# A change to a kernel

A Trainium2 kernel in raw Bass. Each change is traced through the code before it is run; then its result is given, and at the end why.

## The inputs

From the reference program:

~~~python
kernel_name = 'mk_gnn_ffn_d1_gnn_r32_29fac0'
~~~

The reference program's inputs, by name, type and shape:

~~~text
x: float32 [3125, 256]
src: int32 [50000]
dst: int32 [50000]
edge_weight: float32 [50000]
L0_gnn_W: float32 [256, 256]
L0_gnn_b: float32 [256]
L0_ffn_sW1: float32 [256, 256]
L0_ffn_sb1: float32 [256]
L0_ffn_sW2: float32 [256, 128]
L0_ffn_sb2: float32 [128]
L0_ffn_sW3: float32 [128, 256]
L0_ffn_sb3: float32 [256]
L0_ffn_eW1: float32 [4, 256, 128]
L0_ffn_eb1: float32 [4, 128]
L0_ffn_eW2: float32 [4, 128, 64]
L0_ffn_eb2: float32 [4, 64]
L0_ffn_eW3: float32 [4, 64, 256]
L0_ffn_eb3: float32 [4, 256]
L0_ffn_gW: float32 [256, 4]
L0_ffn_gb: float32 [4]
~~~

## The kernel

This version passes the check below. Parts that the changes do not touch are left out, as marked.

~~~python
from collections import namedtuple
from contextlib import ExitStack
import concourse.bass as bass
from concourse import mybir
P = 128
F32 = mybir.dt.float32
I32 = mybir.dt.int32
ALU = mybir.AluOpType
ACT = mybir.ActivationFunctionType
AX_X = mybir.AxisListType.X
LN_EPS = 1e-5
N_NODES, N_EDGES, D = 3125, 50000, 256
KD = D // P
N_TILES = -(-N_NODES // P)
TAIL = N_NODES - (N_TILES - 1) * P
PAIR = 2 * P
N_CHUNKS = -(-N_EDGES // P)
TAIL_EDGES = N_EDGES - (N_CHUNKS - 1) * P
STEP = 8
COLS = 392
E = 4
H1 = 6
GEN = 4
MARGIN = 28
G_TILES = 18
G_NODES = G_TILES * P
G_CHUNKS = -(-(G_NODES + MARGIN) // STEP)
SLOT = 32
TRIPLE = 3
BATCH = 12
QUADS = 3
N_BATCHES = -(-G_CHUNKS // BATCH)
BASES = 4 * N_BATCHES
BELOW = MARGIN
REACH = STEP * (BATCH - 1) + 2 * MARGIN + STEP
RAW_BATCHES = 3
RING = 3
KEEP = 6
ROW_SLOTS = RING * BATCH
WIN = 5
HI = N_TILES
GROUP = 4
BLOCK = 16
STEPS_A, STEPS_B, LOOK = 7, 8, 12
THRESH = STEPS_A * STEPS_B
PADDED = 408
FAR = 1.0e6
Unit = namedtuple("Unit", "kind i tile T tok")
GATHERED = [Unit("G", i, 2 * i, 2, PAIR) for i in range(8)]
GATHERED += [Unit("G", 8 + i, 16 + i, 1, P) for i in range(2)]
DENSE = [Unit("D", 0, 18, 2, PAIR), Unit("D", 1, 20, 2, PAIR), Unit("D", 2, 22, 1, P),
         Unit("D", 3, 23, 2, P + TAIL)]
WINDOWS = [-(-u.tok // WIN) for u in DENSE]
REC0 = [sum(WINDOWS[:v]) for v in range(len(DENSE))]
N_WINDOWS = sum(WINDOWS)
assert N_EDGES == N_NODES * P // STEP and max(WINDOWS) < THRESH
def chunk_at(b, pos):
    order = [TRIPLE * g + i for i in range(TRIPLE) for g in range(4)]
    order = [j for j in order if b * BATCH + j < G_CHUNKS]
    return order[pos]
def batch_size(b):
    return min(BATCH, G_CHUNKS - b * BATCH)
def quad(b, i):
    return [(pos, chunk_at(b, pos)) for pos in range(batch_size(b)) if chunk_at(b, pos) % TRIPLE == i]
def batches_of(u):
    lo, hi = u.tile * P, u.tile * P + u.tok
    step = STEP * BATCH
    return [b for b in range(N_BATCHES) if step * b - BELOW < hi and step * b - BELOW + REACH > lo]
def users_of(b):
    return [u for u in GATHERED if b in batches_of(u)]
GROUPS = [(v, g) for v in range(len(DENSE)) for g in range(-(-WINDOWS[v] // GROUP))]
BLOCKS = [(v, t0, min(BLOCK, WINDOWS[v] - t0)) for v in range(len(DENSE))
          for t0 in range(0, WINDOWS[v], BLOCK)]
def block_of(v, g):
    return BLOCKS.index((v, g * GROUP // BLOCK * BLOCK, min(BLOCK, WINDOWS[v] - g * GROUP // BLOCK * BLOCK)))
def schedule():
    orders = {n: [] for n in ("pe", "act", "dve")}
    done, units = {}, []
    now, clock, gather = 42.0, 2.0, {}
    quads = [(b, i) for b in range(N_BATCHES) for i in range(QUADS)]
    for b, i in quads:
        if (b, i) == (RAW_BATCHES, 0):
            clock = 48.0
        clock += 1.25 * len(quad(b, i))
# ... lines 85 to 89 left out
    names = ("lin", "turn", "l1a", "l1b", "l1c", "l2", "tgt", "spr", "l3")
    waiting = {"G": list(GATHERED), "D": list(DENSE)}
    open_units, merged = [], []
    def put(engine, at, *item):
        orders[engine].append((at, len(orders[engine]), item))
    def after(item, plus=0.0):
        return done[item] + plus if item in done else 1e9
    def quad_ready(b, i):
        t = gather[b, i]
        if i == 0 and b > 0:
            t = max(t, after(("quad", b - 1, QUADS - 1), 0.9))
        if i == 0 and b >= KEEP:
            t = max([t] + [after(("merge", u)) for u in users_of(b - KEEP)])
        return t
    def data_ready(u):
        if u.kind == "G":
            return after(("quad", batches_of(u)[-1], QUADS - 1), 0.9)
        return after(("mult", u.i, HI - 1), 0.9)
    def start_ready(u):
        t = data_ready(u)
        return max(t, after(("lin", units[-1]), 0.8)) if units else t
    def step_ready(name, u):
        q = units.index(u)
        before = units[q - 1] if q else None
        def free(step, plus):
            return after((step, before), plus) if before else 0.0
# ... lines 116 to 119 left out
                "l1c": lambda: after(("l1a", u), 1.0),
                "l2": lambda: after(("l1c", u), 1.0),
                "tgt": lambda: after(("l1a", u), 5.0),
                "spr": lambda: max(after(("tgt", u), 0.6), free("l3", 0.8)),
                "l3": lambda: max(after(("spr", u), 1.0), after(("l2", u), 1.9))}[name]()
    def piece_ready(item):
        if item[0] == "build":
            k = item[1]
            v, g = GROUPS[k]
            t = 27.0 + 1.1 * (REC0[v] + g // 4 * BLOCK + BLOCK)
            t = max(t, after(("build", k - 1), 1.6)) if k else t
            return max(t, after(("mult", v - 1, HI - 1))) if v and g == 0 else t
        _, v, h = item
        if h:
            return 0.0
        t = after(("build", max(k for k, (w, g) in enumerate(GROUPS) if w == v)), 1.0)
        return max(t, after(("lin", DENSE[v - 1]))) if v else t
    def cost(item):
        name = item[0]
        if name in ("quad", "build"):
            return 0.5 if name == "quad" else 0.95
        u = DENSE[item[1]] if name == "mult" else item[1]
        half = u.tok / PAIR
        return {"mult": 0.86 * half, "merge": 0.5 * len(batches_of(u)), "lin": 1.72 * half,
                "turn": 0.44 * half, "l1a": 2.2 * half, "l1b": 1.75 * half, "l1c": 1.75 * half,
                "l2": 1.9 * half, "tgt": 0.25, "spr": 0.86 * half, "l3": 3.2 * half}[name]
    while quads or pieces or open_units or waiting["G"] or waiting["D"]:
        ready = []
# ... lines 148 to 151 left out
        if len(open_units) < 2:
            for u in [waiting[kind][0] for kind in "DG" if waiting[kind]]:
                ready.append((start_ready(u), 1, ("merge" if u.kind == "G" else "lin", u)))
        if pieces:
            ready.append((piece_ready(pieces[0]), 9, pieces[0]))
        now = max(now, min(r[0] for r in ready))
        _, _, item = min((r for r in ready if r[0] <= now), key=lambda r: (r[1], r[0]))
# ... lines 159 to 163 left out
        elif of not in units:
            units.append(of)
            waiting[of.kind].pop(0)
            open_units.append((of, list(names if name == "merge" else names[1:])))
        else:
# ... lines 169 to 222 left out
ORDER, UNITS = schedule()
class WorkingSet:
    pass
def build(nc, x, src, src_tail, dst, dst_tail, nxt, nxt_tail, wgt, wgt_tail, rec, gnn_wt, gnn_b, sw1,
          ew1, b1, sw2, ew2, b2, sw3, ew3, b3, gate_w, gate_b, out, force_general=False):
    table = nc.dram_tensor("normalised_rows", [N_NODES, D], F32)
    assert UNITS[0].tok == PAIR and len(UNITS) == len(GATHERED) + len(DENSE)
    with ExitStack() as ctx:
        def sb(name, shape, dt=F32):
            return ctx.enter_context(nc.sbuf_tensor(name, shape, dt))
        def bank(name):
            return ctx.enter_context(nc.psum_tensor(name, [P, 512], F32))
        def sem(name):
            return ctx.enter_context(nc.semaphore(name))
# ... lines 237 to 263 left out
        thresholds = sb("thresholds", [P, THRESH])
        smaller_n = sb("smaller_n", [P, len(DENSE), THRESH])
        begin_f = sb("begin_f", [P, len(DENSE), THRESH])
        begin_d = sb("begin_d", [P, THRESH])
        begin_i = sb("begin_i", [P, len(DENSE), THRESH], I32)
        rows = sb("rows", [P, ROW_SLOTS, D])
        select = sb("select", [P, RING, BATCH, SLOT])
        windows = sb("windows", [P, KEEP, D])
        place = sb("place", [P, KEEP, REACH])
        records = sb("records", [P, N_WINDOWS, 3], I32)
        hi_i = sb("hi_i", [P, N_WINDOWS], I32)
        lo_i = sb("lo_i", [P, N_WINDOWS], I32)
        hi_f = sb("hi_f", [P, N_WINDOWS])
        lo_f = sb("lo_f", [P, N_WINDOWS])
        wn_f = sb("wn_f", [P, N_WINDOWS])
        low_1h = sb("low_1h", [P, RING, GROUP, P])
        high_1h = sb("high_1h", [P, RING, GROUP, HI])
        node_1h = sb("node_1h", [P, RING, GROUP, WIN])
        high_node = sb("high_node", [P, RING, GROUP, HI, WIN])
# ... lines 283 to 291 left out
        before = sb("before", [P, E, E])
# ... lines 293 to 300 left out
        b2_sb = sb("b2_sb", [P, 3])
        sw3_sb = sb("sw3_sb", [P, D])
        ew3_sb = sb("ew3_sb", [P, 2, D])
        b3_sb = sb("b3_sb", [E + 1, D])
        gate_w_sb = sb("gate_w_sb", [P, KD, E])
        gate_b_sb = sb("gate_b_sb", [P, E])
        sums = [sb(f"sums{k}", [P, KD, PAIR]) for k in range(2)]
        u = WorkingSet()
        u.x1 = [sb(f"x1_{k}", [P, 2, D]) for k in range(2)]
        u.stats = sb("stats", [P, 2, 6])
        u.mv = sb("mv", [P, 2, 2])
        u.std = sb("std", [P, 2])
        u.rstd = sb("rstd", [P, 2])
        u.xn = sb("xn", [P, 2, D])
        u.xt = sb("xt", [P, KD, PAIR])
        u.logit = sb("logit", [P, 2, E])
        u.top = sb("top", [P, 2])
        u.low = sb("low", [P, 2, E])
        u.ex = sb("ex", [P, 2, E])
        u.total = sb("total", [P, 2])
        u.inv = sb("inv", [P, 2])
        u.gate = sb("gate", [P, 2, E])
# ... lines 323 to 344 left out
        agg_ps = ctx.enter_context(nc.psum_tensor("agg_ps", [P, KD, 512], F32))
# ... lines 346 to 349 left out
        def by_half(t):
            return t[:, :].rearrange("p (k n) -> p k n", k=2)
        LG = 0
        MT = P
# ... lines 354 to 400 left out
        s_records = [sem(f"s_records{i}") for i in range(len(BLOCKS))]
        s_split = sem("s_split")
        s_parts = sem("s_parts")
        s_node_hit = sem("s_node_hit")
        s_node_1h = sem("s_node_1h")
        s_onehot = sem("s_onehot")
        s_built = sem("s_built")
        s_build_copied = sem("s_build_copied")
        s_multiplied = sem("s_multiplied")
        s_copied = sem("s_copied")
        s_combined = sem("s_combined")
        s_resid = sem("s_resid")
        s_out = sem("s_out")
        steps_of_unit = (
            "lin x1 stats var std rstd xn turned xt logits logit top low ex total inv gate gtop "
            "ahead tied tied_before glow gex order rank kept ktotal kinv mix mix_turned mixt "
            "h1a h1b h1 l2 h2 spread mixed end y").split()
        s = {n: sem("ffn_" + n) for n in steps_of_unit}
        s_l1 = [sem(f"s_l1_{k}") for k in range(3)]
# ... lines 420 to 426 left out
        ACT_TILES = (3, 3, 3, 2, 2, 2, 1)
        ACT_ROWS = 10
        N_LOADS = 13
        block = ctx.enter_context(nc.Block())
        def rows_of(unit):
            return [min(unit.tok - t * P, P) for t in range(unit.T)]
        def stores_of(unit):
            return 1 if unit.tok % P == 0 else 2
        def stores_before(n):
            return sum(stores_of(unit) for unit in UNITS[:n])
        def gathered_before(n):
            return sum(unit.kind == "G" for unit in UNITS[:n])
        def rows_wait(b, i):
            return 16 * sum(len(quad(c, i)) for c in range(b % RING, b + 1, RING))
        @block.sync
        def _(sp):
            sp.dma_start(src_first[:, :], src[:, 0:RAW_BATCHES * BATCH]).then_inc(s_first_src, 16)
            for g, (t0, n) in enumerate(groups):
                if n == 4:
# ... lines 446 to 448 left out
                    if g == 0:
                        sp.dma_start(dst_i[:, 0:N_CHUNKS - 1], dst).then_inc(s_edges, 16)
                    if g == 1:
                        sp.dma_start(w_all[:, 0:N_CHUNKS - 1], wgt).then_inc(s_edges, 16)
                        sp.dma_start(nxt_i[:, 0:N_CHUNKS - 1], nxt).then_inc(s_nxt, 16)
                else:
                    sp.wait_ge(s_pad, 1)
                    sp.dma_start(x_sb[0:TAIL, t0, :], x[t0 * P:N_NODES, :]).then_inc(s_x[g], 16)
            sp.dma_start(src_all[:, 0:N_CHUNKS - 1], src).then_inc(s_src, 16)
            def load(dst_ap, src_ap):
                sp.dma_start(dst_ap, src_ap).then_inc(s_w, 16)
            def load_records(i):
                v, t0, n = BLOCKS[i]
                if t0 == 0:
                    sp.wait_ge(s_begin_i, v + 1)
                with sp.Fori(0, n) as t:
                    at = sp.value_load(begin_i[0:1, v, bass.ds(t + t0, 1)], min_val=0,
                                       max_val=N_EDGES - P)
                    sp.dma_start(records[:, bass.ds(t + (REC0[v] + t0), 1), :].rearrange(
                        "p t c -> p (t c)"), rec[bass.ds(at, P), :]).then_inc(s_records[i], 16)
            def load_weights():
                load(gnn_b_sb[:, :], gnn_b.to_broadcast([P, D]))
                load(gnn_wt_sb[:, :, :], gnn_wt.rearrange("(k p) n -> p k n", p=P))
                load(gate_w_sb[:, :, :], gate_w.rearrange("(k p) n -> p k n", p=P))
                load(gate_b_sb[:, :], gate_b.to_broadcast([P, E]))
                load(sw1_sb[:, :, :], sw1.rearrange("(k p) n -> p k n", p=P))
                load(ew1_sb[:, :, :, :], ew1)
                load(ew2_sb[:, :, :], ew2)
                load(b1_sb[:, :], b1)
                load(sw2_sb[:, :, :], sw2.rearrange("(k p) n -> p k n", p=P))
                load(b2_sb[:, :], b2)
                load(sw3_sb[:, :], sw3)
                load(ew3_sb[:, :, :], ew3)
                load(b3_sb[:, :], b3)
            def store(n):
                unit = UNITS[n]
                sp.wait_ge(s["y"], n + 1)
                whole, at = unit.tok // P, unit.tile * P
                sp.dma_start(out[at:at + whole * P, :].rearrange("(t p) d -> p t d", p=P),
                             u.y[:, 0:whole, :]).then_inc(s_out, 16)
                if whole < unit.T:
                    sp.dma_start(out[N_NODES - TAIL:N_NODES, :],
                                 u.y[0:TAIL, whole, :]).then_inc(s_out, 16)
# ... lines 492 to 499 left out
            for n in range(stored, len(UNITS)):
                store(n)
            sp.wait_ge(s_out, 16 * stores_before(len(UNITS)))
            for i in range(len(BLOCKS)):
                sp.wait_ge(s_records[i], 16 * BLOCKS[i][2])
        @block.gpsimd
        def _(pool):
# ... lines 507 to 560 left out
        def _(act):
# ... lines 562 to 567 left out
            def store_table(g):
                t0, n = groups[g]
                act.wait_ge(s_normed, g + 1)
                act.wait_ge(s_normed_v, min(g + 1, 6))
                if n == 4:
                    act.dma_start(table[t0 * P:(t0 + n) * P, :].rearrange("(t p) d -> p t d", p=P),
                                  xn_all[:, t0:t0 + n, :]).then_inc(s_table, 16)
                else:
                    act.dma_start(table[t0 * P:N_NODES, :], xn_all[0:TAIL, t0, :]).then_inc(s_table, 16)
            def normalise_rows(b):
                c = slice(b * BATCH, (b + 1) * BATCH)
                act.wait_ge(s_row_var, b + 1)
                act.activation(row_std[:, c], row_mv[:, c, 1], ACT.Sqrt,
                               bias=eps[:, :]).then_inc(s_row_std, 1)
                act.wait_ge(s_row_shift, b + 1)
                for j in range(b * BATCH, b * BATCH + ACT_ROWS):
                    last = act.activation(rows[:, j, :], rows[:, j, :], ACT.Identity,
                                          bias=row_shift[:, j:j + 1], scale=row_rstd[:, j:j + 1])
                last.then_inc(s_row_normed, 1)
# ... lines 587 to 601 left out
            def copy_windows(b):
                full = P if batch_size(b) == BATCH else SLOT * len(quad(b, 0))
                act.wait_ge(s_used[b % RING * QUADS + QUADS - 1], b // RING + 1)
                if b >= KEEP:
                    act.wait_ge(s_merged, 1 + max(unit.i for unit in users_of(b - KEEP)))
                act.activation(windows[0:full, b % KEEP, :], window_ps[0:full, 0:D],
                               ACT.Copy).then_inc(s_windows, 1)
            def copy_built(k):
                v, g = GROUPS[k]
                n = min(GROUP, WINDOWS[v] - g * GROUP)
                act.wait_ge(s_built, k + 1)
                if v and g == 0:
                    act.wait_ge(s_multiplied, v)
                at = g * GROUP * WIN
                act.activation(
                    dense[:, :, at:at + n * WIN].rearrange("p h (w n) -> p w h n", n=WIN),
                    build_ps[:, 0:n * HI * WIN].rearrange("p (w h n) -> p w h n", w=n, h=HI),
                    ACT.Copy).then_inc(s_build_copied, 1)
            def copy_sums(n):
                unit = UNITS[n]
                if unit.kind == "G":
                    act.wait_ge(s_merged, unit.i + 1)
                    from_ps = gathered_ps
                else:
                    act.wait_ge(s_multiplied, unit.i + 1)
                    from_ps = dense_ps
                if n >= 2:
                    act.wait_ge(s["lin"], n - 1)
                act.activation(sums[n % 2][:, :, 0:unit.tok], by_half(from_ps)[:, :, 0:unit.tok],
                               ACT.Copy).then_inc(s_copied, 1)
            def deviation(q):
                T, n = UNITS[q].T, q + 1
                act.wait_ge(s["var"], n)
                act.activation(u.std[:, 0:T], u.mv[:, 0:T, 1], ACT.Sqrt,
                               bias=eps[:, :]).then_inc(s["std"], 1)
            def copy_turned(q):
                tok, n = UNITS[q].tok, q + 1
                act.wait_ge(s["turned"], n)
                if q:
                    act.wait_ge(s_l1[2], q)
                act.activation(u.xt[:, :, 0:tok], by_half(u.mid_ps)[:, :, 0:tok],
                               ACT.Copy).then_inc(s["xt"], 1)
            def gates_exp(q):
                T, n = UNITS[q].T, q + 1
                act.wait_ge(s["low"], n)
                act.activation(u.ex[:, 0:T, :], u.low[:, 0:T, :], ACT.Exp).then_inc(s["ex"], 1)
            def weights_exp(q):
                T, n = UNITS[q].T, q + 1
                act.wait_ge(s["glow"], n)
                act.activation(u.gex[:, 0:T, :], u.glow[:, 0:T, :], ACT.Exp).then_inc(s["gex"], 1)
            def relu1(q, k):
                tok, n = UNITS[q].tok, q + 1
                if k == 0 and q:
                    act.wait_ge(s["l2"], q)
                act.wait_ge(s_l1[k], n)
                for m in (2 * k, 2 * k + 1):
                    last = act.activation(u.h1[:, m, 0:tok],
                                          by_half(u.hid_ps[k % 2])[:, m % 2, 0:tok],
                                          ACT.Relu, bias=b1_sb[:, m:m + 1])
                last.then_inc(s[("h1a", "h1b", "h1")[k]], 1)
            def relu2(q):
                tok, n = UNITS[q].tok, q + 1
                act.wait_ge(s["l2"], n)
                if q:
                    act.wait_ge(s["end"], q)
                act.activation(u.h2[:, 0, 0:tok], u.hid_ps[1][:, 0:tok], ACT.Relu,
                               bias=b2_sb[:, 0:1])
                for k in range(2):
                    last = act.activation(u.h2[:, 1 + k, 0:tok],
                                          by_half(u.hid_ps[0])[:, k, 0:tok],
                                          ACT.Relu, bias=b2_sb[:, 1 + k:2 + k])
                last.then_inc(s["h2"], 1)
# ... lines 674 to 706 left out
        def _(pe):
# ... lines 708 to 736 left out
            def merge(n):
# ... lines 738 to 741 left out
                if n:
                    pe.wait_ge(s["x1"], n)
                lo_node = unit.tile * P
                for b in mine:
# ... lines 746 to 756 left out
            def build_group(k):
                v, g = GROUPS[k]
                pe.wait_ge(s_onehot, k + 1)
                if k:
                    pe.wait_ge(s_build_copied, k)
                width = HI * WIN
                for j in range(min(GROUP, WINDOWS[v] - g * GROUP)):
                    last = pe.matmul(build_ps[:, j * width:(j + 1) * width], low_1h[:, k % RING, j, :],
                                     high_node[:, k % RING, j, :, :].rearrange("p h n -> p (h n)"),
                                     start=True, stop=True)
                last.then_inc(s_built, 1)
            def multiply(v, h):
                if h == 0:
                    pe.wait_ge(s_build_copied, sum(w <= v for w, _ in GROUPS))
                    if v:
                        pe.wait_ge(s_copied, UNITS.index(DENSE[v - 1]) + 1)
                tok = DENSE[v].tok
                for k in range(KD):
                    last = pe.matmul(dense_ps[:, k * PAIR:k * PAIR + tok],
                                     xn_all[:, h, k * P:(k + 1) * P], dense[:, h, 0:tok],
                                     start=(h == 0 and k == 0), stop=(h == HI - 1 and k == KD - 1),
                                     skip_group_check=True)
                if h == HI - 1:
                    last.then_inc(s_multiplied, 1)
            def linear(q, ready):
                unit = UNITS[q]
                if q == 0:
                    pe.wait_ge(s_w, 16 * N_LOADS)
                pe.wait_ge(ready, q + 1)
                if q:
                    pe.wait_ge(s["x1"], q)
                for t, r in enumerate(rows_of(unit)):
                    for k in range(KD):
                        last = pe.matmul(gathered_ps[0:r, t * D:(t + 1) * D],
                                         sums[q % 2][:, k, t * P:t * P + r],
                                         gnn_wt_sb[:, k, :], start=(k == 0), stop=(k == KD - 1))
                last.then_inc(s["lin"], 1)
            def turn(q):
                pe.wait_ge(s["xn"], q + 1)
                if q:
                    pe.wait_ge(s["mixt"], q)
                for t in range(UNITS[q].T):
                    for k in range(KD):
                        last = pe.transpose(u.mid_ps[:, k * PAIR + t * P:k * PAIR + (t + 1) * P],
                                            u.xn[:, t, k * P:(k + 1) * P], ident[:, :])
                last.then_inc(s["turned"], 1)
            def logits(q):
                pe.wait_ge(s["xt"], q + 1)
                for t, r in enumerate(rows_of(UNITS[q])):
                    for k in range(KD):
                        last = pe.matmul(u.mid_ps[0:r, LG + t * E:LG + (t + 1) * E],
                                         u.xt[:, k, t * P:t * P + r], gate_w_sb[:, k, :],
                                         start=(k == 0), stop=(k == KD - 1))
                last.then_inc(s["logits"], 1)
            def layer1(q, b):
                tok = UNITS[q].tok
                if b == 2:
                    pe.wait_ge(s["h1a"], q + 1)
                elif q:
                    pe.wait_ge(s["h2"], q)
                for m in (2 * b, 2 * b + 1):
                    for k in range(KD):
                        w = sw1_sb[:, k, m * P:(m + 1) * P] if m < 2 else ew1_sb[:, k, m - 2, :]
                        last = pe.matmul(by_half(u.hid_ps[b % 2])[:, m % 2, 0:tok],
                                         w, u.xt[:, k, 0:tok],
                                         start=(k == 0), stop=(k == KD - 1))
                last.then_inc(s_l1[b], 1)
            def layer2(q):
                tok = UNITS[q].tok
                pe.wait_ge(s["h1"], q + 1)
                for k in range(KD):
                    pe.matmul(u.hid_ps[1][:, 0:tok], sw2_sb[:, k, :], u.h1[:, k, 0:tok],
                              start=(k == 0), stop=(k == KD - 1))
                for e in range(E):
                    low = 64 * (e % 2)
                    last = pe.matmul(by_half(u.hid_ps[0])[low:low + 64, e // 2, 0:tok],
                                     ew2_sb[:, e, :], u.h1[:, 2 + e, 0:tok], start=True, stop=True)
                last.then_inc(s["l2"], 1)
            def turn_gates(q):
                pe.wait_ge(s["mix"], q + 1)
                for t in range(UNITS[q].T):
                    last = pe.transpose(u.mid_ps[0:E + 1, MT + t * P:MT + (t + 1) * P],
                                        u.mix[:, t, :], ident[:, :])
                last.then_inc(s["mix_turned"], 1)
            def spread(q):
                tok = UNITS[q].tok
                pe.wait_ge(s["mixt"], q + 1)
                if q:
                    pe.wait_ge(s["y"], q)
                for k in range(2):
                    last = pe.matmul(by_half(u.tok_ps)[:, k, 0:tok], owner[:, k, :],
                                     u.mix_t[:, 0:tok], start=True, stop=True)
                last.then_inc(s["spread"], 1)
            def layer3(q):
                pe.wait_ge(s["mixed"], q + 1)
                for t, r in enumerate(rows_of(UNITS[q])):
                    o = u.tok_ps[0:r, t * D:(t + 1) * D]
                    c = slice(t * P, t * P + r)
                    pe.matmul(o, u.h2[:, 0, c], sw3_sb[:, :], start=True, stop=False)
                    for k in range(2):
                        pe.matmul(o, u.h2[:, 1 + k, c], ew3_sb[:, k, :], start=False, stop=False)
                    last = pe.matmul(o, u.mix_t[:, c], b3_sb[:, :], start=False, stop=True)
                last.then_inc(s["end"], 1)
            with pe.If(pe.value_load(flag[0:1, 0:1], min_val=0, max_val=1)):
# ... lines 861 to 866 left out
                        pe.wait_ge(s_gen_sel, step)
                        for k in range(KD):
                            for j in range(GEN):
                                last = pe.matmul(agg_ps[:, k, 0:P],
                                                 rows[:, j, k * P:(k + 1) * P],
                                                 gen_select[:, j, :],
                                                 start=(j == 0), stop=(j == GEN - 1))
                        last.then_inc(s_gen_sum, 1)
                for q in range(len(UNITS)):
                    linear(q, s_combined)
                    turn(q)
                    logits(q)
                    layer1(q, 0)
                    layer1(q, 1)
                    layer1(q, 2)
                    layer2(q)
                    turn_gates(q)
                    spread(q)
                    layer3(q)
            with pe.Else():
                for name, what, *more in ORDER["pe"]:
                    q = UNITS.index(what) if what in UNITS else what
                    if name == "quad":
                        select_quad(q, more[0])
                    elif name == "merge":
                        merge(q)
                    elif name == "build":
                        build_group(q)
                    elif name == "mult":
                        multiply(q, more[0])
                    elif name == "lin":
                        linear(q, s_copied)
                    elif name == "turn":
                        turn(q)
                    elif name == "l1a":
                        logits(q)
                        layer1(q, 0)
                    elif name == "l1b":
                        layer1(q, 1)
                    elif name == "l1c":
                        layer1(q, 2)
# ... lines 908 to 916 left out
        def _(dve):
# ... lines 918 to 934 left out
            def statistics(g):
                t0, n = groups[g]
                r = P if n == 4 else TAIL
                dve.wait_ge(s_x[g], 16)
                for t in range(t0, t0 + n):
                    last = dve.bn_stats(stats0[0:r, t, :], x_sb[0:r, t, :])
                last.then_inc(s_stats0, 1)
                dve.wait_ge(s_stats0, g + 1)
                for t in range(t0, t0 + n):
                    last = dve.bn_aggr(mv0[0:r, t, :], stats0[0:r, t, :])
                last.then_inc(s_var0, 1)
            def reciprocals(g):
                t0, n = groups[g]
                r = P if n == 4 else TAIL
                dve.wait_ge(s_std0, g + 1)
                dve.reciprocal(rstd0[0:r, t0:t0 + n], std0[0:r, t0:t0 + n]).then_inc(s_rstd0, 1)
                dve.wait_ge(s_rstd0, g + 1)
                dve.scalar_tensor_tensor(out=shift0[0:r, t0:t0 + n], in0=mv0[0:r, t0:t0 + n, 0],
                                         scalar=-1.0, in1=rstd0[0:r, t0:t0 + n],
                                         op0=ALU.mult, op1=ALU.mult).then_inc(s_shift0, 1)
                for t in range(t0 + ACT_TILES[g], t0 + n):
                    last = dve.tensor_scalar(xn_all[:, t, :], x_sb[:, t, :], mv0[:, t, 0:1],
# ... lines 957 to 959 left out
            def edge_floats():
                dve.wait_ge(s_edges, 16 * 4)
                dve.tensor_copy(dst_f[:, 0:N_CHUNKS], dst_i[:, 0:N_CHUNKS]).then_inc(s_edge, 1)
                dve.wait_ge(s_const, 3)
                dve.tensor_scalar(steps5[:, :], iota[:, 0:THRESH], float(WIN), None,
                                  ALU.mult).then_inc(s_steps5, 1)
            def count_smaller(v):
                first = DENSE[v].tile * P
# ... lines 968 to 1048 left out
            def choose_path():
                dve.wait_ge(s_check, 8)
                dve.tensor_reduce(fault[:, :], faults[:, :], AX_X, ALU.max).then_inc(s_fault, 1)
                dve.wait_ge(s_fault_t, 1)
                dve.tensor_reduce(worst[:, :], u.mid_ps[0:1, 0:P], AX_X, ALU.max).then_inc(s_worst, 1)
                dve.wait_ge(s_worst, 1)
                dve.tensor_scalar(flag[:, :], worst[:, :], -1.0e9 if force_general else 0.25, None,
                                  ALU.is_gt).then_inc(s_flag, 1)
            def row_statistics(b):
                c = slice(b * BATCH, (b + 1) * BATCH)
                for i in range(QUADS):
                    dve.wait_ge(s_rows[b * QUADS + i], rows_wait(b, i))
                    for pos, _ in quad(b, i):
                        j = b * BATCH + pos
                        last = dve.bn_stats(row_stats[:, j, :], rows[:, j, :])
                last.then_inc(s_row_stats, 1)
                dve.wait_ge(s_row_stats, b + 1)
                for j in range(b * BATCH, (b + 1) * BATCH):
                    last = dve.bn_aggr(row_mv[:, j, :], row_stats[:, j, :])
                last.then_inc(s_row_var, 1)
            def row_shifts(b):
                c = slice(b * BATCH, (b + 1) * BATCH)
                dve.wait_ge(s_row_std, b + 1)
                dve.reciprocal(row_rstd[:, c], row_std[:, c]).then_inc(s_row_rstd, 1)
                dve.wait_ge(s_row_rstd, b + 1)
                dve.scalar_tensor_tensor(out=row_shift[:, c], in0=row_mv[:, c, 0], scalar=-1.0,
                                         in1=row_rstd[:, c], op0=ALU.mult,
                                         op1=ALU.mult).then_inc(s_row_shift, 1)
                for j in range(b * BATCH + ACT_ROWS, (b + 1) * BATCH):
                    last = dve.tensor_scalar(rows[:, j, :], rows[:, j, :], row_mv[:, j, 0:1],
                                             row_rstd[:, j:j + 1], ALU.subtract, ALU.mult)
                last.then_inc(s_row_normed_v, 1)
# ... lines 1081 to 1102 left out
            def selectors(b):
# ... lines 1104 to 1114 left out
                dve.tensor_tensor(chosen, chosen, w_all[:, c].unsqueeze(2).to_broadcast(shape),
                                  ALU.mult).then_inc(s_select, 1)
            def placement(b):
                if b >= KEEP:
                    dve.wait_ge(s_merged, 1 + max(unit.i for unit in users_of(b - KEEP)))
                if b == 0:
                    dve.wait_ge(s_posn, 2)
                dve.tensor_scalar(place[:, b % KEEP, :], iota[:, :], posn[:, b:b + 1], None,
                                  ALU.is_equal).then_inc(s_place, 1)
            def split_records(i):
                v, t0, n = BLOCKS[i]
                c = slice(REC0[v] + t0, REC0[v] + t0 + n)
                dve.wait_ge(s_records[i], 16 * n)
                dve.tensor_scalar(hi_i[:, c], records[:, c, 0], 7, None,
                                  ALU.logical_shift_right).then_inc(s_split, 1)
                dve.tensor_scalar(lo_i[:, c], records[:, c, 0], P - 1, None,
                                  ALU.bitwise_and).then_inc(s_split, 1)
                dve.tensor_copy(wn_f[:, c], records[:, c, 1]).then_inc(s_split, 1)
                dve.wait_ge(s_split, 4 * i + 1)
                dve.tensor_copy(hi_f[:, c], hi_i[:, c])
# ... lines 1135 to 1137 left out
                dve.scalar_tensor_tensor(out=wn_f[:, c], in0=wn_f[:, c], scalar=float(DENSE[v].tile * P),
                                         in1=steps5[:, t0:t0 + n], op0=ALU.subtract,
                                         op1=ALU.subtract).then_inc(s_parts, 1)
            def onehots(k):
                v, g = GROUPS[k]
# ... lines 1143 to 1156 left out
                dve.tensor_tensor(node, node, records[:, c, 2].bitcast(F32).unsqueeze(2).to_broadcast(
                    [P, n, WIN]), ALU.mult).then_inc(s_node_1h, 1)
                dve.tensor_tensor(low, iota[:, 0:P].unsqueeze(1).to_broadcast([P, n, P]),
                                  lo_f[:, c].unsqueeze(2).to_broadcast([P, n, P]), ALU.is_equal)
                dve.wait_ge(s_node_1h, k + 1)
                both = [P, n, HI, WIN]
                dve.tensor_tensor(high_node[:, r, 0:n, :, :], high.unsqueeze(3).to_broadcast(both),
                                  node.unsqueeze(2).to_broadcast(both), ALU.mult).then_inc(s_onehot, 1)
            def add_bias(q):
                unit = UNITS[q]
                if q == 0:
                    dve.wait_ge(s_w, 16 * N_LOADS)
                    dve.wait_ge(s_normed, len(groups))
                xq = x_sb[:, unit.tile:unit.tile + unit.T, :]
                dve.tensor_tensor(xq, xq, gnn_b_sb[:, :].unsqueeze(1).to_broadcast([P, unit.T, D]),
                                  ALU.add).then_inc(s_resid, 1)
            def residual(q):
                unit, T, n = UNITS[q], UNITS[q].T, q + 1
                dve.wait_ge(s_resid, n)
                dve.wait_ge(s["lin"], n)
                x1 = u.x1[q % 2]
                dve.tensor_tensor(x1[:, 0:T, :], by_half(gathered_ps)[:, 0:T, :],
                                  x_sb[:, unit.tile:unit.tile + T, :], ALU.add).then_inc(s["x1"], 1)
                dve.wait_ge(s["x1"], n)
                for t in range(T):
                    last = dve.bn_stats(u.stats[:, t, :], x1[:, t, :])
                last.then_inc(s["stats"], 1)
                dve.wait_ge(s["stats"], n)
                for t in range(T):
                    last = dve.bn_aggr(u.mv[:, t, :], u.stats[:, t, :])
                last.then_inc(s["var"], 1)
            def normalise(q):
                T, n, x1 = UNITS[q].T, q + 1, u.x1[q % 2]
                dve.wait_ge(s["std"], n)
                dve.reciprocal(u.rstd[:, 0:T], u.std[:, 0:T]).then_inc(s["rstd"], 1)
                dve.wait_ge(s["rstd"], n)
                if q:
                    dve.wait_ge(s["turned"], q)
                for t in range(T):
                    last = dve.tensor_scalar(u.xn[:, t, :], x1[:, t, :], u.mv[:, t, 0:1],
                                             u.rstd[:, t:t + 1], ALU.subtract, ALU.mult)
                last.then_inc(s["xn"], 1)
            def wide(v, T):
                return v[:, 0:T].unsqueeze(2).to_broadcast([P, T, E])
            def route(q):
                T, n = UNITS[q].T, q + 1
                R = slice(0, P), slice(0, T)
                each = [P, T, E]
                dve.wait_ge(s["logits"], n)
                dve.tensor_tensor(u.logit[R], u.mid_ps[:, LG:LG + T * E].rearrange(
# ... lines 1207 to 1211 left out
                dve.tensor_tensor(u.low[R], u.logit[R], wide(u.top, T),
                                  ALU.subtract).then_inc(s["low"], 1)
            def rank(q):
                T, n = UNITS[q].T, q + 1
                R = slice(0, P), slice(0, T)
# ... lines 1217 to 1219 left out
                dve.wait_ge(s["total"], n)
                dve.reciprocal(u.inv[R], u.total[R]).then_inc(s["inv"], 1)
                dve.wait_ge(s["inv"], n)
                dve.tensor_tensor(u.gate[R], u.ex[R], wide(u.inv, T), ALU.mult).then_inc(s["gate"], 1)
                dve.wait_ge(s["gate"], n)
                dve.tensor_reduce(u.gtop[R], u.gate[R], AX_X, ALU.max).then_inc(s["gtop"], 1)
# ... lines 1226 to 1229 left out
                dve.tensor_tensor(u.glow[R], u.gate[R], wide(u.gtop, T),
                                  ALU.subtract).then_inc(s["glow"], 1)
                dve.tensor_tensor(u.tied[R], b, a, ALU.is_equal).then_inc(s["tied"], 1)
                dve.wait_ge(s["tied"], n)
                dve.tensor_tensor(u.tied[R], u.tied[R],
                                  before[:, :, :].unsqueeze(1).to_broadcast(two),
                                  ALU.mult).then_inc(s["tied_before"], 1)
                dve.wait_ge(s["tied_before"], n)
                dve.tensor_tensor(u.ahead[R], u.ahead[R], u.tied[R],
# ... lines 1239 to 1241 left out
            def mix(q):
                T, n = UNITS[q].T, q + 1
                R = slice(0, P), slice(0, T)
                dve.wait_ge(s["rank"], n)
                dve.wait_ge(s["gex"], n)
                dve.scalar_tensor_tensor(out=u.kept[R], in0=u.rank[R], scalar=1.5, in1=u.gex[R],
                                         op0=ALU.is_lt, op1=ALU.mult).then_inc(s["kept"], 1)
                dve.wait_ge(s["kept"], n)
                dve.tensor_reduce(u.ktotal[R], u.kept[R], AX_X, ALU.add).then_inc(s["ktotal"], 1)
                dve.wait_ge(s["ktotal"], n)
                dve.reciprocal(u.kinv[R], u.ktotal[R]).then_inc(s["kinv"], 1)
                dve.wait_ge(s["kinv"], n)
                if q:
                    dve.wait_ge(s["mix_turned"], q)
                dve.tensor_tensor(u.mix[:, 0:T, 0:E], u.kept[R], wide(u.kinv, T),
                                  ALU.mult).then_inc(s["mix"], 1)
            def keep_turned(q):
                tok = UNITS[q].tok
                dve.wait_ge(s["mix_turned"], q + 1)
                if q:
                    dve.wait_ge(s["end"], q)
                dve.tensor_copy(u.mix_t[:, 0:tok], u.mid_ps[0:E + 1, MT:MT + tok]
                                ).then_inc(s["mixt"], 1)
            def weigh(q):
                tok = UNITS[q].tok
                dve.wait_ge(s["h2"], q + 1)
                dve.wait_ge(s["spread"], q + 1)
                dve.tensor_tensor(u.h2[:, 1:3, 0:tok], u.h2[:, 1:3, 0:tok],
                                  by_half(u.tok_ps)[:, :, 0:tok], ALU.mult).then_inc(s["mixed"], 1)
            def finish(q):
                T = UNITS[q].T
                dve.wait_ge(s["end"], q + 1)
                if q:
                    dve.wait_ge(s_out, 16 * stores_before(q))
                dve.tensor_tensor(u.y[:, 0:T, :], by_half(u.tok_ps)[:, 0:T, :], u.x1[q % 2][:, 0:T, :],
                                  ALU.add).then_inc(s["y"], 1)
            def fetch_sums(q):
                unit = UNITS[q]
                if q >= 2:
                    dve.wait_ge(s["lin"], q - 1)
                at = unit.tile * P
                dve.tensor_copy(sums[q % 2][:, :, 0:unit.tok],
                                agg_all[:, :, at:at + unit.tok]).then_inc(s_combined, 1)
# ... lines 1285 to 1351 left out
def kernel(x, src, dst, edge_weight, L0_gnn_W, L0_gnn_b, L0_ffn_sW1, L0_ffn_sb1, L0_ffn_sW2,
# ... lines 1353 to 1357 left out
    def chunks(a):
        a = np.asarray(a)
        whole = (N_CHUNKS - 1) * P
        return a[:whole].reshape(N_CHUNKS - 1, P).T, a[whole:].reshape(TAIL_EDGES, 1)
    def row(a):
        return np.asarray(a).reshape(1, -1)
    src, dst, edge_weight = np.asarray(src), np.asarray(dst), np.asarray(edge_weight)
    nxt = np.concatenate([dst[1:], dst[-1:]])
    rec = np.stack([src, dst, edge_weight.view(np.int32)], axis=1)
# ... lines 1367 to 1381 left out
    for name, a in zip(names, laid):
        a = np.ascontiguousarray(a)
        arrays[f"in_{name}"] = a
        args.append(nc.dram_tensor(f"in_{name}", a.shape, mybir.dt.from_np(a.dtype),
                                   kind="ExternalInput").ap())
    out = nc.dram_tensor("out", (N_NODES, D), F32, kind="ExternalOutput").ap()
# ... lines 1388 to 1390 left out
~~~

## The check

Each version is built for the chip and then run in the instruction-level simulator with its race detector on. The run must end, and the outputs must be finite and agree with the reference within bounds. A version can fail by a data race, a semaphore race, a deadlock, NaN or inf, wrong values, a read of memory that it has not written, or a refusal by the build. The simulator fills memory that was never written with NaN and refuses most reads of bytes that still belong to an earlier tile.

## Change 1, to the kernel above

~~~diff
--- before.py
+++ after.py
@@ -51,8 +51,9 @@
 DENSE = [Unit("D", 0, 18, 2, PAIR), Unit("D", 1, 20, 2, PAIR), Unit("D", 2, 22, 1, P),
          Unit("D", 3, 23, 2, P + TAIL)]
 WINDOWS = [-(-u.tok // WIN) for u in DENSE]
-REC0 = [sum(WINDOWS[:v]) for v in range(len(DENSE))]
-N_WINDOWS = sum(WINDOWS)
+LOADED = [-(-n // GROUP) * GROUP for n in WINDOWS]
+REC0 = [sum(LOADED[:v]) for v in range(len(DENSE))]
+N_WINDOWS = sum(LOADED)
 assert N_EDGES == N_NODES * P // STEP and max(WINDOWS) < THRESH
 def chunk_at(b, pos):
     order = [TRIPLE * g + i for i in range(TRIPLE) for g in range(4)]
@@ -69,10 +70,10 @@
 def users_of(b):
     return [u for u in GATHERED if b in batches_of(u)]
 GROUPS = [(v, g) for v in range(len(DENSE)) for g in range(-(-WINDOWS[v] // GROUP))]
-BLOCKS = [(v, t0, min(BLOCK, WINDOWS[v] - t0)) for v in range(len(DENSE))
-          for t0 in range(0, WINDOWS[v], BLOCK)]
+BLOCKS = [(v, t0, min(BLOCK, LOADED[v] - t0)) for v in range(len(DENSE))
+          for t0 in range(0, LOADED[v], BLOCK)]
 def block_of(v, g):
-    return BLOCKS.index((v, g * GROUP // BLOCK * BLOCK, min(BLOCK, WINDOWS[v] - g * GROUP // BLOCK * BLOCK)))
+    return [(w, t0 // BLOCK) for w, t0, _ in BLOCKS].index((v, g * GROUP // BLOCK))
 def schedule():
     orders = {n: [] for n in ("pe", "act", "dve")}
     done, units = {}, []
@@ -126,7 +127,7 @@
         if item[0] == "build":
             k = item[1]
             v, g = GROUPS[k]
-            t = 27.0 + 1.1 * (REC0[v] + g // 4 * BLOCK + BLOCK)
+            t = 24.0 + 0.65 * (REC0[v] + g // 4 * BLOCK + BLOCK)
             t = max(t, after(("build", k - 1), 1.6)) if k else t
             return max(t, after(("mult", v - 1, HI - 1))) if v and g == 0 else t
         _, v, h = item
@@ -270,7 +271,7 @@
         select = sb("select", [P, RING, BATCH, SLOT])
         windows = sb("windows", [P, KEEP, D])
         place = sb("place", [P, KEEP, REACH])
-        records = sb("records", [P, N_WINDOWS, 3], I32)
+        records = sb("records", [P, N_WINDOWS + GROUP, 3], I32)
         hi_i = sb("hi_i", [P, N_WINDOWS], I32)
         lo_i = sb("lo_i", [P, N_WINDOWS], I32)
         hi_f = sb("hi_f", [P, N_WINDOWS])
@@ -307,10 +308,10 @@
         sums = [sb(f"sums{k}", [P, KD, PAIR]) for k in range(2)]
         u = WorkingSet()
         u.x1 = [sb(f"x1_{k}", [P, 2, D]) for k in range(2)]
-        u.stats = sb("stats", [P, 2, 6])
-        u.mv = sb("mv", [P, 2, 2])
-        u.std = sb("std", [P, 2])
-        u.rstd = sb("rstd", [P, 2])
+        u.stats = [sb(f"stats_{k}", [P, 2, 6]) for k in range(2)]
+        u.mv = [sb(f"mv_{k}", [P, 2, 2]) for k in range(2)]
+        u.std = [sb(f"std_{k}", [P, 2]) for k in range(2)]
+        u.rstd = [sb(f"rstd_{k}", [P, 2]) for k in range(2)]
         u.xn = sb("xn", [P, 2, D])
         u.xt = sb("xt", [P, KD, PAIR])
         u.logit = sb("logit", [P, 2, E])
@@ -407,7 +408,7 @@
         s_built = sem("s_built")
         s_build_copied = sem("s_build_copied")
         s_multiplied = sem("s_multiplied")
-        s_copied = sem("s_copied")
+        s_copied = {kind: sem(f"s_copied_{kind}") for kind in "GD"}
         s_combined = sem("s_combined")
         s_resid = sem("s_resid")
         s_out = sem("s_out")
@@ -461,11 +462,13 @@
                 v, t0, n = BLOCKS[i]
                 if t0 == 0:
                     sp.wait_ge(s_begin_i, v + 1)
-                with sp.Fori(0, n) as t:
-                    at = sp.value_load(begin_i[0:1, v, bass.ds(t + t0, 1)], min_val=0,
-                                       max_val=N_EDGES - P)
-                    sp.dma_start(records[:, bass.ds(t + (REC0[v] + t0), 1), :].rearrange(
-                        "p t c -> p (t c)"), rec[bass.ds(at, P), :]).then_inc(s_records[i], 16)
+                with sp.Fori(0, n, GROUP) as t:
+                    _, begins = nc.values_load_multi_w_load_instructions(
+                        begin_i[0:1, v, bass.ds(t + t0, GROUP)], engines=[sp.engine], min_val=0,
+                        max_val=N_EDGES - P)
+                    for k, at in enumerate(begins):
+                        sp.dma_start(records[:, bass.ds(t + (REC0[v] + t0 + k), 1), :].rearrange(
+                            "p t c -> p (t c)"), rec[bass.ds(at, P), :]).then_inc(s_records[i], 16)
             def load_weights():
                 load(gnn_b_sb[:, :], gnn_b.to_broadcast([P, D]))
                 load(gnn_wt_sb[:, :, :], gnn_wt.rearrange("(k p) n -> p k n", p=P))
@@ -628,11 +631,11 @@
                 if n >= 2:
                     act.wait_ge(s["lin"], n - 1)
                 act.activation(sums[n % 2][:, :, 0:unit.tok], by_half(from_ps)[:, :, 0:unit.tok],
-                               ACT.Copy).then_inc(s_copied, 1)
+                               ACT.Copy).then_inc(s_copied[unit.kind], 1)
             def deviation(q):
                 T, n = UNITS[q].T, q + 1
                 act.wait_ge(s["var"], n)
-                act.activation(u.std[:, 0:T], u.mv[:, 0:T, 1], ACT.Sqrt,
+                act.activation(u.std[q % 2][:, 0:T], u.mv[q % 2][:, 0:T, 1], ACT.Sqrt,
                                bias=eps[:, :]).then_inc(s["std"], 1)
             def copy_turned(q):
                 tok, n = UNITS[q].tok, q + 1
@@ -769,7 +772,7 @@
                 if h == 0:
                     pe.wait_ge(s_build_copied, sum(w <= v for w, _ in GROUPS))
                     if v:
-                        pe.wait_ge(s_copied, UNITS.index(DENSE[v - 1]) + 1)
+                        pe.wait_ge(s_copied["D"], v)
                 tok = DENSE[v].tok
                 for k in range(KD):
                     last = pe.matmul(dense_ps[:, k * PAIR:k * PAIR + tok],
@@ -778,11 +781,11 @@
                                      skip_group_check=True)
                 if h == HI - 1:
                     last.then_inc(s_multiplied, 1)
-            def linear(q, ready):
+            def linear(q, ready, count):
                 unit = UNITS[q]
                 if q == 0:
                     pe.wait_ge(s_w, 16 * N_LOADS)
-                pe.wait_ge(ready, q + 1)
+                pe.wait_ge(ready, count)
                 if q:
                     pe.wait_ge(s["x1"], q)
                 for t, r in enumerate(rows_of(unit)):
@@ -873,7 +876,7 @@
                                                  start=(j == 0), stop=(j == GEN - 1))
                         last.then_inc(s_gen_sum, 1)
                 for q in range(len(UNITS)):
-                    linear(q, s_combined)
+                    linear(q, s_combined, q + 1)
                     turn(q)
                     logits(q)
                     layer1(q, 0)
@@ -895,7 +898,7 @@
                     elif name == "mult":
                         multiply(q, more[0])
                     elif name == "lin":
-                        linear(q, s_copied)
+                        linear(q, s_copied[what.kind], what.i + 1)
                     elif name == "turn":
                         turn(q)
                     elif name == "l1a":
@@ -1174,27 +1177,30 @@
                 unit, T, n = UNITS[q], UNITS[q].T, q + 1
                 dve.wait_ge(s_resid, n)
                 dve.wait_ge(s["lin"], n)
+                if q >= 2:
+                    dve.wait_ge(s["xn"], q - 1)
+                    dve.wait_ge(s["y"], q - 1)
                 x1 = u.x1[q % 2]
                 dve.tensor_tensor(x1[:, 0:T, :], by_half(gathered_ps)[:, 0:T, :],
                                   x_sb[:, unit.tile:unit.tile + T, :], ALU.add).then_inc(s["x1"], 1)
                 dve.wait_ge(s["x1"], n)
                 for t in range(T):
-                    last = dve.bn_stats(u.stats[:, t, :], x1[:, t, :])
+                    last = dve.bn_stats(u.stats[q % 2][:, t, :], x1[:, t, :])
                 last.then_inc(s["stats"], 1)
                 dve.wait_ge(s["stats"], n)
                 for t in range(T):
-                    last = dve.bn_aggr(u.mv[:, t, :], u.stats[:, t, :])
+                    last = dve.bn_aggr(u.mv[q % 2][:, t, :], u.stats[q % 2][:, t, :])
                 last.then_inc(s["var"], 1)
             def normalise(q):
                 T, n, x1 = UNITS[q].T, q + 1, u.x1[q % 2]
                 dve.wait_ge(s["std"], n)
-                dve.reciprocal(u.rstd[:, 0:T], u.std[:, 0:T]).then_inc(s["rstd"], 1)
+                dve.reciprocal(u.rstd[q % 2][:, 0:T], u.std[q % 2][:, 0:T]).then_inc(s["rstd"], 1)
                 dve.wait_ge(s["rstd"], n)
                 if q:
                     dve.wait_ge(s["turned"], q)
                 for t in range(T):
-                    last = dve.tensor_scalar(u.xn[:, t, :], x1[:, t, :], u.mv[:, t, 0:1],
-                                             u.rstd[:, t:t + 1], ALU.subtract, ALU.mult)
+                    last = dve.tensor_scalar(u.xn[:, t, :], x1[:, t, :], u.mv[q % 2][:, t, 0:1],
+                                             u.rstd[q % 2][:, t:t + 1], ALU.subtract, ALU.mult)
                 last.then_inc(s["xn"], 1)
             def wide(v, T):
                 return v[:, 0:T].unsqueeze(2).to_broadcast([P, T, E])
~~~

### Trace

1. Hunks in order.
 - `LOADED` rounds `WINDOWS` up to a multiple of `GROUP`. `REC0`, `N_WINDOWS` and `BLOCKS` follow it, and `block_of` is rewritten.
 - The ready time of "build" in `schedule()` becomes `24.0 + 0.65 * (...)`, which can reorder work on PE, ACT and DVE.
 - `records` gains `GROUP` columns.
 - `u.stats`, `u.mv`, `u.std`, `u.rstd` become lists of two.
 - `s_copied` becomes a dict of two semaphores.
 - `load_records` loads four begins per trip and issues four DMAs.
 - `copy_sums`, `multiply` and `linear` use the new semaphores and a `count`.
 - `residual` gains two waits for `q >= 2`; `deviation`, `residual` and `normalise` index by `q % 2`.

2. Window numbers. TAIL = 3125 - 24*128 = 53, so the tokens of DENSE are 256, 256, 128, 181. `WINDOWS` = 52, 52, 26, 37. `LOADED` = 52, 52, 28, 40. `REC0` = 0, 52, 104, 132 and `N_WINDOWS` = 172, against 167 before. `BLOCKS` is 16,16,16,4 twice, then 16,12, then 16,16,8: still 13 blocks, so `s_records` keeps its length. Every block length is divisible by 4.

3. Does `block_of` find the right block? For v=2, g=6 (windows 24 and 25): 24//16 = 1, entry (2, 1), the block at t0=16. For v=3, g=9: 36//16 = 2, the block at t0=32. For v=0, g=12: 48//16 = 3, the block of 4. The pairs are unique, so `index` is exact.

4. Semaphore counts of the records. `Fori(0, n, GROUP)` for n=16 takes t = 0, 4, 8, 12 with four DMAs each: 16 DMAs, 256. For n=12, 192; n=8, 128; n=4, 64. `split_records` waits `16 * n` with n from the same `BLOCKS`, and the end of SP waits `16 * BLOCKS[i][2]`. Each wait is for the full sum on a semaphore that serves only its block. The Trainium skill warns that early engine increments of several DMAs on one semaphore can satisfy an intermediate count; here only the total is awaited, so all have landed.

5. Are addresses in bounds? Last block: REC0 132 + t0 32 + t 4 + k 3 = 171, the last column of 172. If the builder bounds t loosely by 8, 132+32+8+3 = 175, inside the 176 columns of `records`. On the begins side, v=0, t0=48: `ds(48, 4)` ends at 52; even with t bounded by 4 it ends at 56 = THRESH. Both close.

6. Are the extra begins written? For v=2, `begin_i[0:1, 2, 26..27]` is new, and for v=3 columns 37..39. The array is THRESH = 56 wide and `steps5` is built for all 56 thresholds, which suggests full rows, but `count_smaller` is left out in part, so its written width is not shown. For v=3, t=37 the threshold is 2944+185 = 3129, past all nodes, so the count would be near 50000, above `max_val` 49872. The existing window t=36 has threshold 3124, so its count too is very probably above 49872 (about sixteen edges per node); some clamp must already be present. With it, the extra loads of v=3 read `rec` rows from 49872 to 49999, valid. The closing line is unseen; nothing printed points to a failure.

7. What reads the extra columns? `split_records` covers c of n columns; `hi_i`, `lo_i`, `hi_f`, `lo_f`, `wn_f` have 172 columns. `steps5[:, t0:t0 + n]` ends at 52 at most, under 56. `build_group` and `copy_built` still take `min(GROUP, WINDOWS[v] - g * GROUP)`, e.g. 26-24 = 2 for v=2, g=6, so the surplus never reaches PSUM. `dense` columns are unaffected. The printed `s_split` threshold `4 * i + 1` depends on the block index alone, which is unchanged.

8. The load call. `values_load_multi_w_load_instructions` receives a [1, 4] int32 slice and SP's engine, returning several values. Its builder code is not shown. The DMA uses `at` directly inside the loop, and each trip reloads it. Before the loads SP waits `s_begin_i >= v + 1` at t0 == 0, and later blocks of the same v follow on SP. No hazard appears.

9. `s_copied` by kind. Example: units G0, D0, G1. `copy_sums` increments "G", "D", "G". `linear(q, s_copied[what.kind], what.i + 1)` for G1 waits "G" >= 2; for D0, "D" >= 1. Within one kind i rises with the order of opening, since `waiting[kind]` pops from the front. In `multiply`, v=1 waits "D" >= 1, exactly the copy of `DENSE[0]`; v=3 waits 3. That keeps `dense_ps` from being overwritten before its read. Only ACT increments these, in its queue order. The general path gives `linear(q, s_combined, q + 1)`, the old count. Part of `merge` is not shown.

10. Does `sums[n % 2]` stay protected? `copy_sums(n)` still waits `lin >= n - 1`, so unit n-2's read has finished. Linears are in unit order because `start_ready` waits on `lin` of `units[-1]`.

11. Doubled statistics. For q=2, `residual` writes `stats[0]`, `mv[0]`. Earlier readers are `bn_aggr` of unit 0 (before `var` 1), ACT's `deviation` of unit 0 (`std` 1, awaited by `normalise(0)` before `xn` 1), and `normalise(0)` itself. The new `wait_ge(s["xn"], 1)` covers all. ACT then writes `std[0]` after `var` 3, itself after that wait, so the reciprocal of unit 0 is over. `rstd[0]` is rewritten later still. For q=1 the other buffers are fresh. Last q=13: `xn >= 12` means units 0 to 11, the right buffer 1 predecessor being 11.

12. Can the new waits block DVE? `residual(q)` waits `y >= q - 1`, i.e. `finish(q-2)`, on DVE itself. If DVE's order put `residual(q)` before `finish(q-2)`, it would hang. In `schedule()`, a unit opens only when `len(open_units) < 2`. "spr" requires the previous unit's l3, so closing is in order; hence lin(q) comes after l3(q-2) on PE, and the DVE work follows these with unseen offsets. `x1[q % 2]` is shared by the same pair, so the opposite order would already give a wrong `finish` value. `s["xn"]` similarly precedes turn and everything after. In the general path PE goes unit by unit, consistent with it. DVE's order lines are left out; no inversion is visible.

13. Build timing. Earlier "build" changes static order only. PE's `build_group(k)` waits `s_onehot`, ACT's copy waits `s_built`; the `after` edges keep build order and place a dense unit's first build after the prior unit's multiplication. Where SP interleaves stores with record loads is left out, so a cross-engine cycle there cannot be traced; none shows.

14. Space: `records` grows 108 bytes, five window arrays 20 bytes each, the statistics 2*(12+4+2+2)*4 = 160 bytes more at most in padding-free terms. Small growth, and one extra semaphore.

15. Weighing. No fault is found. The riskiest new access is the read of `begin_i` at surplus windows, whose writer is partly hidden; `steps5` over all THRESH columns supports it. Next is the new DVE wait on `y`, supported by the two-open-units rule. The forecast is a pass.

Verdict before the run: it passes the check (chance of passing: 77 in 100).

### Result

The version passed the check. It also gave the right result on a Trainium2 chip.

## Why change 1 passed

A near version failed with a data race:

~~~text
RaceCondition: Single-core race (core 0)
WRITE(mv) without proper synchronization with prior op READ(mv) which is Activation instruction #237, but this WRITE is only synchronized with Activation instructions through #235.
Prior Instruction I-3232 : ACT Activation wait:S[ffn_var]>=9 out=[dt.float32@std_set:[[2, 128], [1, 2]]] in=[dt.float32@mv_set+1:[[4, 128], [2, 2]], dt.float32@eps_set:[[1, 128], [1, 1]], 1, 0] func=ActivationFunctionType.Sqrt  update:S[ffn_std]++1
Current Instruction I-8281 : DVE BNStatsAggregate wait:S[ffn_stats]>=10 out=[dt.float32@mv_set:[[4, 128], [1, 2]]] in=[dt.float32@stats_set:[[12, 128], [1, 6]]]  update:S[ffn_var]++1
~~~

From that version to this one:

~~~diff
--- before.py
+++ after.py
@@ -309,8 +309,8 @@
         u = WorkingSet()
         u.x1 = [sb(f"x1_{k}", [P, 2, D]) for k in range(2)]
-        u.stats = sb("stats", [P, 2, 6])
-        u.mv = sb("mv", [P, 2, 2])
-        u.std = sb("std", [P, 2])
-        u.rstd = sb("rstd", [P, 2])
+        u.stats = [sb(f"stats_{k}", [P, 2, 6]) for k in range(2)]
+        u.mv = [sb(f"mv_{k}", [P, 2, 2]) for k in range(2)]
+        u.std = [sb(f"std_{k}", [P, 2]) for k in range(2)]
+        u.rstd = [sb(f"rstd_{k}", [P, 2]) for k in range(2)]
         u.xn = sb("xn", [P, 2, D])
         u.xt = sb("xt", [P, KD, PAIR])
@@ -636,5 +636,5 @@
                 T, n = UNITS[q].T, q + 1
                 act.wait_ge(s["var"], n)
-                act.activation(u.std[:, 0:T], u.mv[:, 0:T, 1], ACT.Sqrt,
+                act.activation(u.std[q % 2][:, 0:T], u.mv[q % 2][:, 0:T, 1], ACT.Sqrt,
                                bias=eps[:, :]).then_inc(s["std"], 1)
             def copy_turned(q):
@@ -1178,4 +1178,7 @@
                 dve.wait_ge(s_resid, n)
                 dve.wait_ge(s["lin"], n)
+                if q >= 2:
+                    dve.wait_ge(s["xn"], q - 1)
+                    dve.wait_ge(s["y"], q - 1)
                 x1 = u.x1[q % 2]
                 dve.tensor_tensor(x1[:, 0:T, :], by_half(gathered_ps)[:, 0:T, :],
@@ -1183,20 +1186,20 @@
                 dve.wait_ge(s["x1"], n)
                 for t in range(T):
-                    last = dve.bn_stats(u.stats[:, t, :], x1[:, t, :])
+                    last = dve.bn_stats(u.stats[q % 2][:, t, :], x1[:, t, :])
                 last.then_inc(s["stats"], 1)
                 dve.wait_ge(s["stats"], n)
                 for t in range(T):
-                    last = dve.bn_aggr(u.mv[:, t, :], u.stats[:, t, :])
+                    last = dve.bn_aggr(u.mv[q % 2][:, t, :], u.stats[q % 2][:, t, :])
                 last.then_inc(s["var"], 1)
             def normalise(q):
                 T, n, x1 = UNITS[q].T, q + 1, u.x1[q % 2]
                 dve.wait_ge(s["std"], n)
-                dve.reciprocal(u.rstd[:, 0:T], u.std[:, 0:T]).then_inc(s["rstd"], 1)
+                dve.reciprocal(u.rstd[q % 2][:, 0:T], u.std[q % 2][:, 0:T]).then_inc(s["rstd"], 1)
                 dve.wait_ge(s["rstd"], n)
                 if q:
                     dve.wait_ge(s["turned"], q)
                 for t in range(T):
-                    last = dve.tensor_scalar(u.xn[:, t, :], x1[:, t, :], u.mv[:, t, 0:1],
-                                             u.rstd[:, t:t + 1], ALU.subtract, ALU.mult)
+                    last = dve.tensor_scalar(u.xn[:, t, :], x1[:, t, :], u.mv[q % 2][:, t, 0:1],
+                                             u.rstd[q % 2][:, t:t + 1], ALU.subtract, ALU.mult)
                 last.then_inc(s["xn"], 1)
             def wide(v, T):
~~~

The risky place is the per-unit statistics. The change reorders the static schedule through the "build" time `24.0 + 0.65 * (...)`, so DVE can reach `residual` of one unit before the previous unit's `deviation` and `normalise` are over.

The near version's message shows this on the single `mv`. ACT's Sqrt waiting `ffn_var>=9`, which is unit q=8, reads `mv`. The DVE `bn_aggr` waiting `ffn_stats>=10`, unit q=9, writes `mv` while synchronized with ACT only through #235, not #237. Nothing printed in `residual` there waits for `std` of the previous unit.

In this version q=8 uses `u.mv[0]` and q=9 uses `u.mv[1]`, so that pair no longer shares bytes. Reuse now comes two units later, and `dve.wait_ge(s["xn"], q - 1)` closes it: for q=10 it waits 9, and `xn` 9 follows `normalise(8)`, which itself waited `std` 9. So ACT's read of `mv[0]` and the reads of `std[0]` and `rstd[0]` are finished first. `dve.wait_ge(s["y"], q - 1)` orders the reuse of `x1[q % 2]` in the same way.

The rule, from the message, is that a write needs a wait that covers the earlier read on the other engine. The chip result is reported for this version only; none is given for the near version.

The trace in hindsight. The forecast was right. Step 11 decided it: two buffers, and `xn >= q - 1` before the third use; its numbers recount correctly. Step 14 overcounts one growth: it gives "five window arrays 20 bytes each" and "`records` grows 108 bytes", which hold (9 columns of 12 bytes; 5 of 4), but "2*(12+4+2+2)*4 = 160 bytes more at most" is the new total; the growth is 80 bytes. Steps 6, 8, 12 and 13 rested on left-out lines: the written width and clamp of `begin_i`, the load helper, DVE's order and SP's interleaving. The passing run settles those doubts for this version. The trace did not say that the single `mv` would race under the new order.

To carry over. When a change reorders units in a static schedule, check each single buffer that one engine writes per unit and another reads: either the writer waits for that reader, or the buffer is doubled with a wait covering the use two units back.
